# A change to a kernel

A Trainium2 kernel in raw Bass. Each change is traced through the code before it is run; then its result is given, and at the end why.

## The inputs

From the reference program:

~~~python
kernel_name = 'mk_vit_tower_d1_tok_img512_r4_b5b8f3'
~~~

The reference program's inputs, by name, type and shape:

~~~text
x: float32 [64, 112, 112, 3]
L0_tok_conv_w: float32 [16, 16, 15, 128]
L0_tok_conv_b: float32 [128]
L0_tok_gamma: float32 [128]
L0_tok_beta: float32 [128]
L0_tok_dense_w: float32 [128, 128]
L0_tok_dense_b: float32 [128]
L0_attn_gamma: float32 [128]
L0_attn_w_qkv: float32 [128, 1536]
L0_attn_w_out: float32 [512, 128]
L0_ffn_Wg: float32 [128, 8]
L0_ffn_W1: float32 [8, 128, 512]
L0_ffn_b1: float32 [8, 512]
L0_ffn_W2: float32 [8, 512, 128]
L0_ffn_b2: float32 [8, 128]
~~~

## The kernel

This version passes the check below. Parts that the changes do not touch are left out, as marked.

~~~python
from contextlib import ExitStack
import numpy as np
import concourse.bass as bass
from concourse import mybir
F32 = mybir.dt.float32
F32R = mybir.dt.float32r
F16 = mybir.dt.float16
ALU = mybir.AluOpType
ACT = mybir.ActivationFunctionType
AX_X = mybir.AxisListType.X
D = 128
N = 49
IMAGES = 64
GROUPS = 8
GI = IMAGES // GROUPS
T = GI * N
TOKENS = IMAGES * N
PATCH, SIDE, CH = 16, 7, 3
K_CONV = 960
KC = 8
KP = K_CONV // KC
PARTS = 4
PC = KC // PARTS
PAIRS = 4
HD = 64
QT = T // 4
EXPERTS, DFF = 8, 512
FC = EXPERTS * DFF // D
W1_PART = EXPERTS * DFF // GROUPS
TAB = 64
LOG_SCALE = 2.0 ** 20
RMS_FLOOR = (1e-8 ** 2 / D) * 1e-5
C_IDENT, C_CENTRE, C_HEADS, C_HEADROWS, C_NEGID, C_COS, C_SIN = 0, 128, 256, 384, 512, 561, 610
C_WIDTH = C_SIN + 49
V_CONVB, V_GAMMA, V_BETA, V_DENSEB, V_ATTNG, V_B1, V_B2 = 0, 1, 2, 3, 4, 5, 37
V_WIDTH = 45
def vit_tower(nc, patches, shifted_w, vectors, dense_w, w_qkv, w_out, w_gate, w1, w2, consts, out):
    with ExitStack() as ctx:
        def sem(name):
            return ctx.enter_context(nc.semaphore(name))
        def sb(name, shape, dt=F32, scope=ctx):
            return scope.enter_context(nc.sbuf_tensor(name, shape, dt))
        psum = ctx.enter_context(nc.psum_tensor("psum", [128, 8, 512], F32))
# ... lines 44 to 69 left out
        with ExitStack() as own:
# ... lines 71 to 128 left out
            def _(sp):
                for c in range(PARTS):
                    sp.dma_start(shifts[:, c, :, :], shifted_w[:, c, :, :]).then_inc(shifts_in[c], 16)
                    sp.dma_start(patch[:, PC * c:PC * c + PC, :], patches[0, :, PC * c:PC * c + PC, :]).then_inc(patch_in[c], 16)
                sp.dma_start(qkv_raw, w_qkv).then_inc(qkv_in, 16)
                def next_patches(g):
                    for c in range(PARTS):
                        sp.wait_ge(conv_done, (g - 1) * (PARTS) + c + 1)
                        sp.dma_start(patch[:, PC * c:PC * c + PC, :],
                                     patches[bass.ds(g, 1), :, PC * c:PC * c + PC, :].rearrange("a p c t -> p (a c) t")).then_inc(patch_in[c], 16)
                next_patches(1)
                sp.dma_start(w1_raw, w1).then_inc(ffn_in, 16)
                with sp.Fori(2, GROUPS) as g:
                    next_patches(g)
            @block.scalar
            def _(act):
                act.preload_act_table_set("natural_log_exp_and_others")
                act.dma_start(vec[:, :], vectors).then_inc(small_in, 16)
                act.dma_start(const[:, :], consts).then_inc(small_in, 16)
                act.dma_start(dense_raw[:, :], dense_w).then_inc(small_in, 16)
                act.dma_start(wo_sb[:, :, :], w_out).then_inc(attn_in, 16)
                act.dma_start(wg_sb[:, :], w_gate).then_inc(attn_in, 16)
                def leave_conv(g):
                    act.wait_ge(conv_done, (g + 1) * (PARTS))
                    if not (isinstance(g, int) and g == 0):
                        act.wait_ge(var1_done, g)
                    nc.scalar.activation(square[:, :], Y, ACT.Square, bias=conv_bc[:, 0:1]).then_inc(y_out, 1)
                    if not (isinstance(g, int) and g == 0):
                        act.wait_ge(y_normed_done, g)
                    nc.scalar.activation(y[:, :], Y, ACT.Identity, bias=conv_bc[:, 0:1]).then_inc(y_out, 1)
                def norm1(g):
                    act.wait_ge(var1_done, g + 1)
                    nc.scalar.activation(log1[:, :], VAR1, ACT.Ln, bias=eps_conv).then_inc(log1_done, 1)
                    act.wait_ge(log1_done, g + 1)
                    nc.scalar.activation(rstd1[:, :], log1[:, :], ACT.Exp, scale=-0.5).then_inc(rstd1_done, 1)
                def leave_dense(g):
                    act.wait_ge(dense_done, 2 * g + 1)
                    nc.scalar.activation(square2[:, :], CENTRED, ACT.Square, bias=dense_bc[:, 0:1]).then_inc(square2_done, 1)
                    act.wait_ge(dense_done, 2 * g + 2)
                    nc.scalar.activation(residual[:, bass.ds(g * T, T)], PLAIN, ACT.Identity, bias=dense_b[:, 0:1]).then_inc(residual_done, 1)
                def norm2(g):
                    act.wait_ge(floored_done, g + 1)
                    nc.scalar.activation(log2[:, :], floored[:, :], ACT.Ln, scale=LOG_SCALE).then_inc(log2_done, 1)
                    act.wait_ge(log2_done, g + 1)
                    if not (isinstance(g, int) and g == 0):
                        act.wait_ge(normed_done, g)
                    nc.scalar.activation(rstd2[:, :], log2[:, :], ACT.Exp, scale=-0.5, bias=ln_shift).then_inc(rstd2_done, 1)
                def split_w1(i):
                    here = bass.ds(i * W1_PART, W1_PART)
                    nc.scalar.activation(w1_hi[:, here], w1_raw[:, here], ACT.Copy).then_inc(w1_hi_done, 1)
                act.wait_ge(bias_ready, 3)
                leave_conv(0)
                norm1(0)
                act.wait_ge(qkv_steps, 1)
                nc.scalar.activation(wqk_hi[:, 0, :], qkv_raw[:, 0:8 * D], ACT.Copy).then_inc(qkv_hi_done, 1)
                nc.scalar.activation(wv_hi[:, :], qkv_raw[:, 8 * D:12 * D], ACT.Copy).then_inc(qkv_hi_done, 1)
                leave_conv(1)
                leave_dense(0)
                act.wait_ge(ffn_in, 16)
                split_w1(0)
                with act.Fori(2, GROUPS) as g:
                    norm2(g - 2)
                    norm1(g - 1)
                    split_w1(g - 1)
                    leave_conv(g)
                    leave_dense(g - 1)
                norm2(GROUPS - 2)
                norm1(GROUPS - 1)
                split_w1(GROUPS - 1)
                leave_dense(GROUPS - 1)
                norm2(GROUPS - 1)
# ... lines 200 to 240 left out
                def scale1(g):
                    dve.wait_ge(rstd1_done, g + 1)
                    dve.wait_ge(y_out, 2 * g + 2)
                    if not (isinstance(g, int) and g == 0):
                        dve.wait_ge(dense_done, 2 * g)
                    nc.vector.tensor_tensor(y_normed[:, :], y[:, :], rstd1[:, :], ALU.mult).then_inc(y_normed_done, 1)
# ... lines 247 to 269 left out
            def _(pool):
                for t in (k_hi, k_lo, *v_hi, *v_lo):
                    nc.gpsimd.memset(t[:, :, :, :].bitcast(F32), 0.0).then_inc(kv_fill, 1)
                pool.wait_ge(qkv_in, 16)
                pool.wait_ge(small_in, 48)
                nc.gpsimd.tensor_scalar(qkv_raw, qkv_raw, vec[:, V_ATTNG:V_ATTNG + 1], None, ALU.mult).then_inc(qkv_steps, 1)
                pool.wait_ge(qkv_hi_done, 2)
                nc.gpsimd.tensor_tensor(wv_lo[:, :], qkv_raw[:, 8 * D:12 * D], wv_hi[:, :].bitcast(F32), ALU.subtract).then_inc(qkv_steps, 1)
                nc.gpsimd.tensor_tensor(wqk_lo[:, 0, :], qkv_raw[:, 0:8 * D], wqk_hi[:, 0, :].bitcast(F32), ALU.subtract).then_inc(qkv_steps, 1)
                with pool.Fori(0, GROUPS) as i:
                    pool.wait_ge(w1_hi_done, i + 1)
                    here = bass.ds(i * W1_PART, W1_PART)
                    nc.gpsimd.tensor_tensor(w1_lo[:, here], w1_raw[:, here], w1_hi[:, here].bitcast(F32), ALU.subtract).then_inc(qkv_steps, 1)
            @block.tensor
            def _(pe):
                def conv(g, first, last):
                    if first == 0 and not (isinstance(g, int) and g == 0):
                        pe.wait_ge(y_out, 2 * g)
                    for c in range(first, last):
                        if c % PC == 0:
                            pe.wait_ge(patch_in[c // PC], 16 * g + 16)
                            if isinstance(g, int) and g == 0:
                                pe.wait_ge(conv_ready, c // PC + 1)
                        mm = pe.matmul(Y, conv_w[:, c, :], patch[:, c, :], start=(c == 0), stop=(c == KC - 1))
                        if c % PC == PC - 1:
                            mm.then_inc(conv_done, 1)
                def variance1(g):
                    pe.wait_ge(y_out, 2 * g + 1)
                    if not (isinstance(g, int) and g == 0):
                        pe.wait_ge(log1_done, g)
                    pe.matmul(VAR1, ones_mean[:, :], square[:, :], start=True, stop=True).then_inc(var1_done, 1)
                def dense(g):
                    pe.wait_ge(y_normed_done, g + 1)
                    if not (isinstance(g, int) and g == 0):
                        pe.wait_ge(normed_done, g)
                    pe.matmul(CENTRED, dense_c[:, :], y_normed[:, :], start=True, stop=True).then_inc(dense_done, 1)
                    if not (isinstance(g, int) and g == 0):
                        pe.wait_ge(residual_done, g)
                    pe.matmul(PLAIN, dense_g[:, :], y_normed[:, :], start=True, stop=True).then_inc(dense_done, 1)
                def variance2(g):
                    pe.wait_ge(square2_done, g + 1)
                    if not (isinstance(g, int) and g == 0):
                        pe.wait_ge(floored_done, g)
                    pe.matmul(VAR2, ones_mean[:, :], square2[:, :], start=True, stop=True).then_inc(var2_done, 1)
                conv(0, 0, KC)
                pe.wait_ge(dense_ready, 1)
                pe.matmul(BIAS[:, 0:1], centre, vec[:, V_CONVB:V_CONVB + 1], start=True, stop=True)
                pe.matmul(BIAS[:, 1:2], dense_raw[:, :], vec[:, V_BETA:V_BETA + 1], start=True, stop=True).then_inc(bias_mm, 1)
                pe.wait_ge(bias_ready, 2)
                pe.matmul(BIAS[:, 2:3], centre, dense_b[:, :], start=True, stop=True).then_inc(bias_mm, 1)
                pe.wait_ge(fills, 5)
                conv(1, 0, 3)
                variance1(0)
                conv(1, 3, KC)
                dense(0)
                with pe.Fori(2, GROUPS) as g:
                    conv(g, 0, 1)
                    variance2(g - 2)
                    conv(g, 1, 3)
                    variance1(g - 1)
                    conv(g, 3, KC)
                    dense(g - 1)
                variance2(GROUPS - 2)
                variance1(GROUPS - 1)
                dense(GROUPS - 1)
                variance2(GROUPS - 1)
        with ExitStack() as own:
# ... lines 337 to 402 left out
            WIDE = N + 1
            BANK_QK, BANK_SCORES, BANK_V = (RING, RING + 1), RING + 2, RING + 2
            K, Q = 0, 1
            V_ITEMS = GROUPS * GI // 2
            def images(tile, width=N):
                return tile[:, 0:GI * width].rearrange("p (b n) -> p b n", b=GI)
            def before(g, j, back):
                return (g, j - back) if j >= back else (g - 1, j - back + PAIRS)
            def v_item(g, j, odd):
                return (g, j + 1, odd) if j < 3 else (g + 1, 0, 1 - odd)
            def known(g):
                return isinstance(g, int)
            def exists(pair_or_group):
                g = pair_or_group[0] if isinstance(pair_or_group, tuple) else pair_or_group
                return not known(g) or 0 <= g < GROUPS
            LAST = GROUPS - 1
            def out_bank(g):
                return RING + 1 if known(g) and g == LAST else X0
            def spread_bank(g, i):
                if known(g) and g >= LAST - 1:
                    return ((RING, RING + 2), (LG, OUT))[g - (LAST - 1)][i]
                return X0
            FIRST, PAST = 3, GROUPS - 1
# ... lines 426 to 438 left out
            def _(pe):
                def project(g, j, odd, side):
                    n = PAIRS * g + j
                    if j == 0 and side == K:
                        pe.wait_ge(x_lo_done, g + 1)
                    for swapped in range(2):
                        if side == Q:
                            pe.wait_ge(term_done[swapped], n + 1)
                        elif not (known(g) and n == 0):
                            pe.wait_ge(term_done[2 + swapped], n)
                        at = ((1 - side) * PAIRS + j) * D
                        hi, lo = wqk_hi[:, swapped, at:at + D], wqk_lo[:, swapped, at:at + D]
                        to = images(psum[:, BANK_QK[swapped], :], WIDE)
                        pe.matmul(to, hi, x_hi[odd][:, :, 0:WIDE], start=True, stop=False)
                        pe.matmul(to, hi, x_lo[odd][:, :, 0:WIDE], start=False, stop=False)
                        pe.matmul(to, lo, x_hi[odd][:, :, 0:WIDE], start=False, stop=True).then_inc(proj_done, 1)
                def values(g, p, odd):
                    pe.wait_ge(x_lo_done, g + 1)
# ... lines 457 to 466 left out
                    pe.matmul(to, lo, wv_hi[:, :], start=False, stop=False)
                    pe.matmul(to, hi, wv_lo[:, :], start=False, stop=True).then_inc(values_done, 1)
                def scores(g, j):
                    n = PAIRS * g + j
                    pe.wait_ge(qk_hi_done, 3 * n + 3)
                    pe.wait_ge(v_lo_done, min(n + 3, V_ITEMS) if known(g) else n + 3)
                    pe.ldweights(headrows[:, :], tile_position=(0, 0))
                    to = psum[:, BANK_SCORES, :]
# ... lines 475 to 481 left out
                def logits(g, j):
                    n = PAIRS * g + j
                    pe.wait_ge(neg_done, n + 1)
                    pe.wait_ge(low_k_done, 2 * n + 2)
                    pe.wait_ge(low_q_done, n + 1)
                    if not (known(g) and n == 0):
                        pe.wait_ge(prob_done, 2 * n)
                    pe.matmul(psum[:, LG, 0:T], heads_r[:, :], neg_max[:, j % 2, :], start=True, stop=False)
                    for b in range(GI):
                        to = psum[:, LG, b * N:b * N + N]
                        qs = slice(b * N, b * N + N)
                        pe.matmul(to, k_hi[:, j, b, :], q_hi[:, j, qs], start=False, stop=False)
                        pe.matmul(to, k_hi[:, j, b, :], q_lo[:, j, qs], start=False, stop=False)
                        mm = pe.matmul(to, k_lo[:, j, b, :], q_hi[:, j, qs], start=False, stop=(b == GI - 1))
                    mm.then_inc(logits_done, 1)
                def weigh(g, j, odd):
                    n = PAIRS * g + j
                    pe.wait_ge(prob_lo_done, n + 1)
                    if not (known(g) and n == 0):
                        pe.wait_ge(log_den_done, n)
                    pe.matmul(psum[:, DEN, 0:T], headrows[:, :], prob_hi[:, j % 2, :], start=True, stop=False)
                    pe.matmul(psum[:, DEN, 0:T], headrows[:, :], prob_lo[:, j % 2, :], start=False, stop=True).then_inc(den_done, 1)
                    if j == 0:
                        pe.wait_ge(v_lo_done, GI // 2 * (g + 1))
                    if not (known(g) and n == 0):
                        pe.wait_ge(heads_done, n)
                    for b in range(GI):
                        to = psum[:, OUT, b * N:b * N + N]
                        ps = slice(b * N, b * N + N)
                        pe.matmul(to, v_hi[odd][:, b, j, :], prob_hi[:, j % 2, ps], start=True, stop=False)
                        pe.matmul(to, v_hi[odd][:, b, j, :], prob_lo[:, j % 2, ps], start=False, stop=False)
                        mm = pe.matmul(to, v_lo[odd][:, b, j, :], prob_hi[:, j % 2, ps], start=False, stop=True)
                    mm.then_inc(pv_done, 1)
                def project_out(g, j):
                    pe.wait_ge(heads_done, PAIRS * g + j + 1)
                    if j == 0 and not (known(g) and (g == 0 or g == LAST)):
                        pe.wait_ge(log3_done, g)
                    mm = pe.matmul(psum[:, out_bank(g), 0:T], wo_sb[:, j, :], heads_out[:, j, :], start=(j == 0), stop=(j == PAIRS - 1))
                    if j == PAIRS - 1:
                        mm.then_inc(attn_done, 1)
                def centre_h(g):
                    pe.wait_ge(h1_done, g + 1)
                    if not (known(g) and g == 0):
                        pe.wait_ge(top_done, g)
                    pe.matmul(psum[:, X1, 0:T], centre, residual[:, bass.ds(g * T, T)], start=True, stop=True).then_inc(centre_done, 1)
                def variance3(g):
                    pe.wait_ge(square3_done, g + 1)
                    if not (known(g) and g == 0):
                        pe.wait_ge(scales_done, min(2 * g, 2 * (LAST - 1)) if known(g) else 2 * g)
                    if known(g) and g == LAST:
                        pe.wait_ge(log3_done, g)
                    pe.matmul(psum[:, X0, 0:T], ones_mean[:, :], square3[:, :], start=True, stop=True).then_inc(var3_done, 1)
                def router(g):
                    pe.wait_ge(ffn_x_done, g + 1)
                    for t in range(4):
                        mm = pe.matmul(psum[0:QT, X1, 8 * t:8 * t + 8], ffn_x[:, t * QT:t * QT + QT], wg_sb[:, :], start=True, stop=True)
                    mm.then_inc(router_done, 1)
                def spread(g, i):
                    pe.wait_ge(diag_done, 2 * g + i + 1)
                    if i and not (known(g) and g >= LAST - 1):
                        pe.wait_ge(scales_done, 2 * g + 1)
                    elif not (known(g) and g >= LAST - 1):
                        pe.wait_ge(h1_done, g + 2)
                    pe.matmul(psum[:, spread_bank(g, i), 0:T], ones[0:QT, :], weight_diag[:, 4 * i:4 * i + 4, :], start=True, stop=True).then_inc(spread_done, 1)
                def slot(g, j, odd):
                    out_proj = j == 3 and exists(g - 1) and not (known(g) and g > LAST)
                    if exists(g):
                        project(g, j, odd, K)
                    if out_proj:
                        project_out(g - 1, 0)
                    if exists(g) and exists(v_item(g, j, odd)):
                        values(*v_item(g, j, odd))
                    if out_proj:
                        project_out(g - 1, 1)
                    if exists(before(g, j, 2)):
                        logits(*before(g, j, 2))
                    if j == 1 and exists(g - 3):
                        spread(g - 3, 1)
                    if out_proj:
                        project_out(g - 1, 2)
                    if exists(g):
                        project(g, j, odd, Q)
                    if exists(before(g, j, 3)):
                        weigh(*before(g, j, 3), odd if j >= 3 else 1 - odd)
                    if exists(before(g, j, 1)):
                        scores(*before(g, j, 1))
                    if out_proj:
                        project_out(g - 1, 3)
                    if j == 0 and exists(g - 2):
                        centre_h(g - 2)
                    if j == 0 and exists(g - 3):
                        spread(g - 3, 0)
                    if j == 1 and exists(g - 2):
                        variance3(g - 2)
                    if j == 2 and exists(g - 2):
                        router(g - 2)
                    if known(g) and g > LAST:
                        project_out(LAST, j)
# ... lines 580 to 591 left out
            def _(act):
                def high_x(g, odd):
                    if not (known(g) and g < 2):
                        act.wait_ge(proj_done, 4 * PAIRS * (g - 1))
                        act.wait_ge(values_done, GI // 2 * (g - 1))
                    nc.scalar.activation(x_hi[odd][:, :, 0:N], normed[:, bass.ds(g * T, T)].rearrange("p (b n) -> p b n", b=GI),
                                         ACT.Copy).then_inc(x_hi_done, 1)
                def high_q(g, j):
                    act.wait_ge(rope_done, 2 * (PAIRS * g + j) + 2)
                    nc.scalar.activation(q_hi[:, j, :], q_sum[:, j % 2, :], ACT.Copy).then_inc(qk_hi_done, 1)
                def high_k(g, j):
                    n = PAIRS * g + j
# ... lines 604 to 606 left out
                    for h in range(2):
                        rows = slice(TAB * h, TAB * h + TAB)
                        nc.scalar.activation(k_hi[rows, j, :, TAB * h:TAB * h + N],
                                             images(k_sum[rows, j % 2, :]), ACT.Copy).then_inc(qk_hi_done, 1)
                def high_values(g, p, odd):
                    act.wait_ge(values_done, GI // 2 * g + p + 1)
                    if not (known(g) and g < 2):
                        act.wait_ge(pv_done, PAIRS * (g - 1))
                    for b in range(2):
                        for h in range(2):
                            src = psum[TAB * b:TAB * b + N, BANK_V, :].rearrange("p (j h d) -> p j h d", j=PAIRS, h=2)
                            nc.scalar.activation(v_hi[odd][TAB * h:TAB * h + N, 2 * p + b, :, HD * h:HD * h + HD],
                                                 src[:, :, h, :], ACT.Copy).then_inc(v_hi_done, 1)
                def exponent(g, j):
                    n = PAIRS * g + j
                    act.wait_ge(logits_done, n + 1)
                    if not (known(g) and n < 2):
                        act.wait_ge(prob_lo_done, n - 1)
                    nc.scalar.activation(prob[:, j % 2, :], psum[:, LG, 0:T], ACT.Exp, scale=HD ** -0.5).then_inc(prob_done, 1)
                    if not (known(g) and n < 2):
                        act.wait_ge(pv_done, n - 1)
                    nc.scalar.activation(prob_hi[:, j % 2, :], psum[:, LG, 0:T], ACT.Exp, scale=HD ** -0.5).then_inc(prob_done, 1)
                def inverse(g, j):
                    n = PAIRS * g + j
                    act.wait_ge(den_done, n + 1)
                    if not (known(g) and n == 0):
                        act.wait_ge(heads_done, n)
                    nc.scalar.activation(inv_den[:, :], psum[:, DEN, 0:T], ACT.Ln).then_inc(log_den_done, 1)
                    act.wait_ge(log_den_done, n + 1)
                    nc.scalar.activation(inv_den[:, :], inv_den[:, :], ACT.Exp, scale=-1.0).then_inc(inv_done, 1)
                def square_h(g):
                    act.wait_ge(centre_done, g + 1)
                    if not (known(g) and g == 0):
                        act.wait_ge(ffn_x_done, g)
                    nc.scalar.activation(square3[:, :], psum[:, X1, 0:T], ACT.Square).then_inc(square3_done, 1)
                def norm3(g):
                    act.wait_ge(var3_done, g + 1)
                    nc.scalar.activation(rstd3[:, :], psum[:, X0, 0:T], ACT.Ln, bias=eps_ln).then_inc(log3_done, 1)
                    act.wait_ge(log3_done, g + 1)
                    nc.scalar.activation(rstd3[:, :], rstd3[:, :], ACT.Exp, scale=-0.5).then_inc(rstd3_done, 1)
                def router_ratio(g):
                    act.wait_ge(small_done, 4 * g + 1)
                    nc.scalar.activation(ratio[:, :], gap[:, :], ACT.Exp).then_inc(ratio_done, 1)
                def keep_input(g):
                    act.wait_ge(ffn_x_done, g + 1)
                    nc.scalar.activation(normed[:, bass.ds(g * T, T)], ffn_x[:, :], ACT.Copy).then_inc(ffn_in_done, 1)
                def keep_scales(g, i):
                    act.wait_ge(spread_done, 2 * g + i + 1)
                    nc.scalar.activation(scales[:, bass.ds(g, 1), i * T:i * T + T], psum[:, spread_bank(g, i), 0:T].unsqueeze(1), ACT.Copy).then_inc(scales_done, 1)
                def slot(g, j, odd):
                    if exists(before(g, j, 1)):
# ... lines 658 to 692 left out
            def _(dve):
                def low_x(g, odd):
                    dve.wait_ge(x_hi_done, g + 1)
                    if not (known(g) and g < 2):
                        dve.wait_ge(proj_done, 4 * PAIRS * (g - 1))
                        dve.wait_ge(values_done, GI // 2 * (g - 1))
                    nc.vector.tensor_tensor(x_lo[odd][:, :, 0:N], normed[:, bass.ds(g * T, T)].rearrange("p (b n) -> p b n", b=GI),
                                            x_hi[odd][:, :, 0:N].bitcast(F32), ALU.subtract).then_inc(x_lo_done, 1)
                def rope(g, j, side):
                    n = PAIRS * g + j
                    for i, table in ((2 * side, cos), (2 * side + 1, sin)):
                        dve.wait_ge(proj_done, 4 * n + i + 1)
                        if not (known(g) and n == 0):
                            dve.wait_ge(rope_done, 2 * n - 1 + side)
                        nc.vector.tensor_tensor(images(term[:, i, :]), images(psum[:, BANK_QK[i % 2], :], WIDE)[:, :, 0:N], table,
                                                ALU.mult).then_inc(term_done[i], 1)
# ... lines 709 to 716 left out
                def row_maximum(g, j):
                    n = PAIRS * g + j
                    dve.wait_ge(scores_done, n + 1)
                    if not (known(g) and n < 2):
                        dve.wait_ge(neg_done, n - 1)
                    nc.vector.tensor_reduce(row_max[:, j % 2, :], images(psum[:, BANK_SCORES, :]), AX_X, ALU.max).then_inc(max_done, 1)
                def low_prob(g, j):
                    n = PAIRS * g + j
                    dve.wait_ge(prob_done, 2 * n + 2)
                    if not (known(g) and n < 2):
                        dve.wait_ge(pv_done, n - 1)
                    nc.vector.tensor_tensor(prob_lo[:, j % 2, :], prob[:, j % 2, :], prob_hi[:, j % 2, :], ALU.subtract).then_inc(prob_lo_done, 1)
                def normalise(g, j):
                    n = PAIRS * g + j
                    dve.wait_ge(inv_done, n + 1)
                    dve.wait_ge(pv_done, n + 1)
                    if j == 0 and not (known(g) and g == 0):
                        dve.wait_ge(attn_done, g)
                    nc.vector.tensor_tensor(heads_out[:, j, :], psum[:, OUT, 0:T], inv_den[:, :], ALU.mult).then_inc(heads_done, 1)
                def add_residual(g):
                    dve.wait_ge(attn_done, g + 1)
                    here = residual[:, bass.ds(g * T, T)]
                    nc.vector.tensor_tensor(here, psum[:, out_bank(g), 0:T], here, ALU.add).then_inc(h1_done, 1)
                def norm_ffn(g):
                    dve.wait_ge(rstd3_done, g + 1)
                    if not (known(g) and g == 0):
                        dve.wait_ge(ffn_in_done, g)
                    nc.vector.tensor_tensor(ffn_x[:, :], psum[:, X1, 0:T], rstd3[:, :], ALU.mult).then_inc(ffn_x_done, 1)
                def router_top(g):
                    for t in range(4):
                        done = nc.vector.max(out=top[:, t, :], in_=psum[0:QT, X1, 8 * t:8 * t + 8])
                    done.then_inc(top_done, 1)
                    dve.wait_ge(top_done, g + 1)
                    nc.vector.tensor_tensor(gap[:, :], top[:, :, 1], top[:, :, 0], ALU.subtract).then_inc(small_done, 1)
                def weights_sum(g):
                    dve.wait_ge(ratio_done, g + 1)
                    nc.vector.tensor_scalar(den2[:, :], ratio[:, :], 1.0, None, ALU.add).then_inc(small_done, 1)
                def weights_first(g):
                    dve.wait_ge(small_done, 4 * g + 2)
                    nc.vector.reciprocal(weight[:, 0, :], den2[:, :]).then_inc(small_done, 1)
                def weights_second(g):
                    dve.wait_ge(small_done, 4 * g + 3)
                    nc.vector.tensor_tensor(weight[:, 1, :], weight[:, 0, :], ratio[:, :], ALU.mult).then_inc(small_done, 1)
                def weights_diag(g, i):
                    dve.wait_ge(small_done, 4 * g + 4)
                    nc.vector.tensor_tensor(weight_diag[:, 4 * i:4 * i + 4, :], weight[:, i, :].unsqueeze(2).broadcast_to([QT, 4, QT]),
                                            ident[0:QT, 0:QT].unsqueeze(1).broadcast_to([QT, 4, QT]), ALU.mult).then_inc(diag_done, 1)
                def router_weights(g):
                    weights_sum(g)
                    weights_first(g)
                    weights_second(g)
                    weights_diag(g, 0)
                    weights_diag(g, 1)
                def slot(g, j, odd):
                    weigh_last = j == 0 and exists(g - 3)
                    if weigh_last:
                        weights_sum(g - 3)
                    if exists(g):
                        rope(g, j, K)
                    if weigh_last:
                        weights_first(g - 3)
                    if exists(before(g, j, 3)):
                        low_prob(*before(g, j, 3))
                    if weigh_last:
                        weights_second(g - 3)
                    if j == 3 and exists(g - 2):
                        dve.wait_ge(router_done, g - 1)
                    if exists(g - 1):
                        normalise(g - 1, j)
                    if j == 0 and exists(g - 2):
                        add_residual(g - 2)
                    if weigh_last:
                        weights_diag(g - 3, 0)
                    if j == 1 and exists(g - 3):
                        weights_diag(g - 3, 1)
                    if j == 1 and exists(g + 1):
                        low_x(g + 1, 1 - odd)
                    if j == 2 and exists(g - 2):
                        norm_ffn(g - 2)
                    if j == 3 and exists(g - 2):
                        router_top(g - 2)
                    if exists(g) and exists(v_item(g, j, odd)):
                        low_values(*v_item(g, j, odd))
                    if exists(g):
                        rope(g, j, Q)
                    if exists(before(g, j, 1)):
                        row_maximum(*before(g, j, 1))
                for t in (*x_hi, *x_lo):
                    nc.vector.memset(t[:, :, N:TAB].bitcast(F32), 0.0).then_inc(x_fill, 1)
                low_x(0, 0)
# ... lines 807 to 814 left out
            @block.gpsimd
            def _(pool):
                def rope_sum(g, j, side):
                    n = PAIRS * g + j
                    if not (known(g) and n < 2):
                        pool.wait_ge(low_k_done, 2 * (n - 1))
                        pool.wait_ge(low_q_done, n - 1)
                    pool.wait_ge(term_done[2 * side], n + 1)
                    pool.wait_ge(term_done[2 * side + 1], n + 1)
                    to = (k_sum, q_sum)[side]
                    nc.gpsimd.tensor_tensor(to[:, j % 2, :], term[:, 2 * side, :], term[:, 2 * side + 1, :], ALU.add).then_inc(rope_done, 1)
                def low_k(g, j):
                    n = PAIRS * g + j
                    for h in range(2):
                        rows = slice(TAB * h, TAB * h + TAB)
                        pool.wait_ge(qk_hi_done, 3 * n + 1 + h)
                        if h:
                            pool.wait_ge(low_k_done, 2 * n + 1)
                        nc.gpsimd.tensor_tensor(k_lo[rows, j, :, TAB * h:TAB * h + N], images(k_sum[rows, j % 2, :]),
                                                k_hi[rows, j, :, TAB * h:TAB * h + N], ALU.subtract).then_inc(low_k_done, 1)
                    pool.wait_ge(low_k_done, 2 * n + 2)
                def low_q(g, j):
                    n = PAIRS * g + j
                    pool.wait_ge(rope_done, 2 * n + 2)
                    pool.wait_ge(qk_hi_done, 3 * n + 3)
                    nc.gpsimd.tensor_tensor(q_lo[:, j, :], q_sum[:, j % 2, :], q_hi[:, j, :], ALU.subtract).then_inc(low_q_done, 1)
                def negate(g, j):
                    n = PAIRS * g + j
                    pool.wait_ge(max_done, n + 1)
                    if not (known(g) and n < 2):
                        pool.wait_ge(logits_done, n - 1)
                    nc.gpsimd.tensor_tensor(neg_max[:, j % 2, :].rearrange("p (b n) -> p b n", b=GI),
                                            row_max[:, j % 2, :].unsqueeze(2).broadcast_to([128, GI, N]), neg_id, ALU.mult).then_inc(neg_done, 1)
                def slot(g, j):
                    if exists(before(g, j, 2)):
                        negate(*before(g, j, 2))
                    if exists(before(g, j, 1)):
                        low_q(*before(g, j, 1))
                    if exists(g):
                        rope_sum(g, j, K)
                    if exists(before(g, j, 1)):
                        low_k(*before(g, j, 1))
                    if exists(g):
                        rope_sum(g, j, Q)
                for j in range(PAIRS):
                    slot(0, j)
                with pool.Fori(1, GROUPS) as g:
                    for j in range(PAIRS):
                        slot(g, j)
                slot(GROUPS, 0)
                slot(GROUPS, 1)
        two.close()
        with ExitStack() as own:
            DEPTH = 4
            LEAD = 4
            f_hi = sb("f_hi", [128, TOKENS], F32R, own)
            f_lo = sb("f_lo", [128, TOKENS], F32R, own)
            w2_sb = sb("w2_sb", [128, FC, D], F32, own)
            scaled = sb("scaled", [128, DEPTH, 2 * T], F32, own)
            act_out = sb("act_out", [128, DEPTH, 2 * T], F32, own)
            hidden = sb("hidden", [128, DEPTH, T], F32, own)
            result = sb("result", [128, 2, T], F32, own)
            W2_PARTS = 8
            w2_in = [sem(f"w2_in{i}") for i in range(W2_PARTS)]
            f_hi_done = sem("f_hi_done")
            f_split = sem("f_split")
            up_done = sem("up_done")
            scaled_done = sem("scaled_done")
            gelu_done = sem("gelu_done")
            hidden_done = sem("hidden_done")
            down_done = sem("down_done")
            result_done = sem("result_done")
            stored = sem("stored")
            SUM = 7
            block = own.enter_context(nc.Block())
            @block.tensor
            def _(pe):
                def up(g, c):
                    n = FC * g + c
                    if c == 0:
                        pe.wait_ge(f_split, g + 1)
                    if not (isinstance(g, int) and n < DEPTH):
                        pe.wait_ge(scaled_done, n - DEPTH + 1)
                    xs = bass.ds(g * T, T)
                    to = psum[:, c % DEPTH, 0:T]
                    ws = slice(c * D, c * D + D)
                    pe.matmul(to, w1_hi[:, ws], f_hi[:, xs], start=True, stop=False)
                    pe.matmul(to, w1_hi[:, ws], f_lo[:, xs], start=False, stop=False)
                    pe.matmul(to, w1_lo[:, ws], f_hi[:, xs], start=False, stop=True).then_inc(up_done, 1)
                def down(g, c):
                    pe.wait_ge(hidden_done, FC * g + c + 1)
                    if isinstance(g, int) and g == 0 and c % (FC // W2_PARTS) == 0:
                        pe.wait_ge(w2_in[c // (FC // W2_PARTS)], 16)
                    if c == 0 and not (isinstance(g, int) and g == 0):
                        pe.wait_ge(result_done, g)
                    pe.matmul(psum[:, SUM, 0:T], w2_sb[:, c, :], hidden[:, c % DEPTH, :],
                              start=(c == 0), stop=(c == FC - 1)).then_inc(down_done, 1)
                for c in range(LEAD):
                    up(0, c)
                for c in range(LEAD, FC):
                    up(0, c)
                    down(0, c - LEAD)
                pe.wait_ge(w2_in[W2_PARTS - 1], 16)
                with pe.Fori(1, GROUPS) as g:
                    for c in range(FC):
                        up(g, c)
                        if c < LEAD:
                            down(g - 1, FC - LEAD + c)
                        else:
                            down(g, c - LEAD)
                for c in range(FC - LEAD, FC):
                    down(GROUPS - 1, c)
            @block.vector
            def _(dve):
                def split(g):
                    here = bass.ds(g * T, T)
                    nc.vector.tensor_copy(f_hi[:, here], normed[:, here]).then_inc(f_hi_done, 1)
                    dve.wait_ge(f_hi_done, g + 1)
                    nc.vector.tensor_tensor(f_lo[:, here], normed[:, here], f_hi[:, here].bitcast(F32), ALU.subtract).then_inc(f_split, 1)
                def scale(g, c):
                    n = FC * g + c
                    dve.wait_ge(up_done, n + 1)
                    if not (isinstance(g, int) and n < DEPTH):
                        dve.wait_ge(gelu_done, n - DEPTH + 1)
                    nc.vector.tensor_tensor(scaled[:, c % DEPTH, :].rearrange("p (i t) -> p i t", i=2),
                                            psum[:, c % DEPTH, 0:T].unsqueeze(1).broadcast_to([128, 2, T]),
                                            scales[:, bass.ds(g, 1), :].rearrange("p a (i t) -> p (a i) t", i=2),
                                            ALU.mult).then_inc(scaled_done, 1)
                def finish(g):
                    dve.wait_ge(down_done, FC * (g + 1))
                    if not (isinstance(g, int) and g == 0):
                        dve.wait_ge(stored, 16 * g)
                    nc.vector.scalar_tensor_tensor(out=result[:, 0, :], in0=psum[:, SUM, 0:T], scalar=b2_sum,
                                                   in1=residual[:, bass.ds(g * T, T)], op0=ALU.add, op1=ALU.add).then_inc(result_done, 1)
                split(0)
                for c in range(FC):
                    scale(0, c)
                    if c == FC // 2:
                        split(1)
                with dve.Fori(1, GROUPS - 1) as g:
                    for c in range(FC):
                        if c == LEAD:
                            finish(g - 1)
                        scale(g, c)
                        if c == FC // 2:
                            split(g + 1)
                last = GROUPS - 1
                for c in range(FC):
                    if c == LEAD:
                        finish(last - 1)
                    scale(last, c)
                finish(last)
            @block.scalar
            def _(act):
                def gelu(g, c):
                    n = FC * g + c
                    act.wait_ge(scaled_done, n + 1)
                    if not (isinstance(g, int) and n < DEPTH):
                        act.wait_ge(hidden_done, n - DEPTH + 1)
                    nc.scalar.activation(act_out[:, c % DEPTH, :], scaled[:, c % DEPTH, :], ACT.Gelu,
                                         bias=vec[:, V_B1 + c:V_B1 + c + 1]).then_inc(gelu_done, 1)
                act.preload_act_table(ACT.Gelu)
                for c in range(FC):
                    gelu(0, c)
                with act.Fori(1, GROUPS) as g:
                    for c in range(FC):
                        gelu(g, c)
            @block.gpsimd
            def _(pool):
                def add(g, c):
                    n = FC * g + c
                    pool.wait_ge(gelu_done, n + 1)
                    if not (isinstance(g, int) and n < DEPTH):
                        pool.wait_ge(down_done, n - DEPTH + 1)
                    nc.gpsimd.tensor_tensor(hidden[:, c % DEPTH, :], act_out[:, c % DEPTH, 0:T], act_out[:, c % DEPTH, T:2 * T],
                                            ALU.add).then_inc(hidden_done, 1)
                for c in range(FC):
                    add(0, c)
                with pool.Fori(1, GROUPS) as g:
                    for c in range(FC):
                        add(g, c)
            @block.sync
            def _(sp):
                for i in range(W2_PARTS):
                    part = slice(i * FC // W2_PARTS, (i + 1) * FC // W2_PARTS)
                    sp.dma_start(w2_sb[:, part, :], w2[:, part, :]).then_inc(w2_in[i], 16)
                with sp.Fori(0, GROUPS) as g:
                    sp.wait_ge(result_done, g + 1)
                    sp.dma_start(out[:, bass.ds(g * T, T)], result[:, 0, :]).then_inc(stored, 16)
                sp.wait_ge(stored, 16 * GROUPS)
# ... lines 1005 to 1020 left out
def _patch_order():
    return [(a, b) for a in range(-1, PATCH + 1) for b in range(-1, PATCH + 1)
            if not (a in (-1, PATCH) and b in (-1, PATCH))]
# ... lines 1024 to 1033 left out
def _layout_conv(w):
    out = np.zeros((5, PATCH + 2, PATCH + 2, CH, D), w.dtype)
    w = w.reshape(PATCH, PATCH, 5, CH, D)
    for s, (dy, dx) in enumerate(((0, 0), (0, -1), (0, 1), (-1, 0), (1, 0))):
        out[s, 1 + dy:1 + dy + PATCH, 1 + dx:1 + dx + PATCH] = w[:, :, s]
    order = np.array(_patch_order()) + 1
    out = out[:, order[:, 0], order[:, 1]].reshape(5, PARTS, PC, KP, D)
    return np.ascontiguousarray(out.transpose(3, 1, 0, 2, 4).reshape(KP, PARTS, 5, PC * D))
def kernel(x, L0_tok_conv_w, L0_tok_conv_b, L0_tok_gamma, L0_tok_beta, L0_tok_dense_w, L0_tok_dense_b,
# ... lines 1043 to 1045 left out
    def arr(a):
        return np.asarray(a)
# ... lines 1048 to 1067 left out
    ins = [nc.dram_tensor(f"in_{k}", v.shape, mybir.dt.from_np(v.dtype), kind="ExternalInput").ap() for k, v in arrays.items()]
    out = nc.dram_tensor("out_0", (D, TOKENS), F32, kind="ExternalOutput").ap()
# ... lines 1070 to 1074 left out
~~~

## The check

Each version is built for the chip and then run in the instruction-level simulator with its race detector on. The run must end, and the outputs must be finite and agree with the reference within bounds. A version can fail by a data race, a semaphore race, a deadlock, NaN or inf, wrong values, a read of memory that it has not written, or a refusal by the build. The simulator fills memory that was never written with NaN and refuses most reads of bytes that still belong to an earlier tile.

## Change 1, to the kernel above

~~~diff
--- before.py
+++ after.py
@@ -555,12 +555,12 @@
                         project_out(g - 1, 1)
                     if exists(before(g, j, 2)):
                         logits(*before(g, j, 2))
-                    if j == 1 and exists(g - 3):
-                        spread(g - 3, 1)
                     if out_proj:
                         project_out(g - 1, 2)
                     if exists(g):
                         project(g, j, odd, Q)
+                    if j == 1 and exists(g - 3):
+                        spread(g - 3, 1)
                     if exists(before(g, j, 3)):
                         weigh(*before(g, j, 3), odd if j >= 3 else 1 - odd)
                     if exists(before(g, j, 1)):
@@ -773,6 +773,8 @@
                         weights_sum(g - 3)
                     if exists(g):
                         rope(g, j, K)
+                    if j == 1 and exists(g - 3):
+                        weights_diag(g - 3, 1)
                     if weigh_last:
                         weights_first(g - 3)
                     if exists(before(g, j, 3)):
@@ -787,8 +789,6 @@
                         add_residual(g - 2)
                     if weigh_last:
                         weights_diag(g - 3, 0)
-                    if j == 1 and exists(g - 3):
-                        weights_diag(g - 3, 1)
                     if j == 1 and exists(g + 1):
                         low_x(g + 1, 1 - odd)
                     if j == 2 and exists(g - 2):
@@ -866,13 +866,19 @@
         two.close()
         with ExitStack() as own:
             DEPTH = 4
-            LEAD = 4
+            HIDDEN = 8
+            LEAD = 6
+            SPLIT_EVERY = 4
             f_hi = sb("f_hi", [128, TOKENS], F32R, own)
             f_lo = sb("f_lo", [128, TOKENS], F32R, own)
             w2_sb = sb("w2_sb", [128, FC, D], F32, own)
             scaled = sb("scaled", [128, DEPTH, 2 * T], F32, own)
             act_out = sb("act_out", [128, DEPTH, 2 * T], F32, own)
-            hidden = sb("hidden", [128, DEPTH, T], F32, own)
+            hidden = sb("hidden", [128, HIDDEN, T], F32, own)
+            hidden_hi = sb("hidden_hi", [128, 2, T], F32R, own)
+            hidden_lo = sb("hidden_lo", [128, 2, T], F32R, own)
+            w2_hi = sb("w2_hi", [128, FC // SPLIT_EVERY, D], F32R, own)
+            w2_lo = sb("w2_lo", [128, FC // SPLIT_EVERY, D], F32R, own)
             result = sb("result", [128, 2, T], F32, own)
             W2_PARTS = 8
             w2_in = [sem(f"w2_in{i}") for i in range(W2_PARTS)]
@@ -882,10 +888,19 @@
             scaled_done = sem("scaled_done")
             gelu_done = sem("gelu_done")
             hidden_done = sem("hidden_done")
+            w2_hi_done = sem("w2_hi_done")
+            w2_lo_done = sem("w2_lo_done")
+            hidden_hi_done = sem("hidden_hi_done")
+            hidden_lo_done = sem("hidden_lo_done")
             down_done = sem("down_done")
             result_done = sem("result_done")
             stored = sem("stored")
             SUM = 7
+            HIGH_LAG, LOW_LAG = 3, 4
+            def in_parts(c):
+                return c % SPLIT_EVERY == SPLIT_EVERY - 1
+            def part_count(g, c):
+                return FC // SPLIT_EVERY * g + c // SPLIT_EVERY
             block = own.enter_context(nc.Block())
             @block.tensor
             def _(pe):
@@ -902,19 +917,30 @@
                     pe.matmul(to, w1_hi[:, ws], f_lo[:, xs], start=False, stop=False)
                     pe.matmul(to, w1_lo[:, ws], f_hi[:, xs], start=False, stop=True).then_inc(up_done, 1)
                 def down(g, c):
+                    if c == 0 and not (isinstance(g, int) and g == 0):
+                        pe.wait_ge(result_done, g)
+                    to = psum[:, SUM, 0:T]
+                    if in_parts(c):
+                        part = part_count(g, c)
+                        if isinstance(g, int) and g == 0:
+                            pe.wait_ge(w2_lo_done, part + 1)
+                        pe.wait_ge(hidden_lo_done, part + 1)
+                        w = c // SPLIT_EVERY
+                        pe.matmul(to, w2_hi[:, w, :], hidden_hi[:, w % 2, :], start=False, stop=False)
+                        pe.matmul(to, w2_hi[:, w, :], hidden_lo[:, w % 2, :], start=False, stop=False)
+                        pe.matmul(to, w2_lo[:, w, :], hidden_hi[:, w % 2, :], start=False, stop=(c == FC - 1)).then_inc(down_done, 1)
+                        return
                     pe.wait_ge(hidden_done, FC * g + c + 1)
                     if isinstance(g, int) and g == 0 and c % (FC // W2_PARTS) == 0:
                         pe.wait_ge(w2_in[c // (FC // W2_PARTS)], 16)
-                    if c == 0 and not (isinstance(g, int) and g == 0):
-                        pe.wait_ge(result_done, g)
-                    pe.matmul(psum[:, SUM, 0:T], w2_sb[:, c, :], hidden[:, c % DEPTH, :],
-                              start=(c == 0), stop=(c == FC - 1)).then_inc(down_done, 1)
+                    pe.matmul(to, w2_sb[:, c, :], hidden[:, c % HIDDEN, :], start=(c == 0), stop=False).then_inc(down_done, 1)
                 for c in range(LEAD):
                     up(0, c)
                 for c in range(LEAD, FC):
                     up(0, c)
                     down(0, c - LEAD)
                 pe.wait_ge(w2_in[W2_PARTS - 1], 16)
+                pe.wait_ge(w2_lo_done, FC // SPLIT_EVERY)
                 with pe.Fori(1, GROUPS) as g:
                     for c in range(FC):
                         up(g, c)
@@ -940,29 +966,48 @@
                                             psum[:, c % DEPTH, 0:T].unsqueeze(1).broadcast_to([128, 2, T]),
                                             scales[:, bass.ds(g, 1), :].rearrange("p a (i t) -> p (a i) t", i=2),
                                             ALU.mult).then_inc(scaled_done, 1)
+                def low_w2(w):
+                    dve.wait_ge(w2_hi_done, w + 1)
+                    c = SPLIT_EVERY * w + SPLIT_EVERY - 1
+                    nc.vector.tensor_tensor(w2_lo[:, w, :], w2_sb[:, c, :], w2_hi[:, w, :].bitcast(F32), ALU.subtract).then_inc(w2_lo_done, 1)
+                def low_hidden(g, c):
+                    part = part_count(g, c)
+                    dve.wait_ge(hidden_hi_done, part + 1)
+                    if not (isinstance(g, int) and part < 2):
+                        dve.wait_ge(down_done, FC * g + c - 2 * SPLIT_EVERY + 1)
+                    at = c // SPLIT_EVERY % 2
+                    nc.vector.tensor_tensor(hidden_lo[:, at, :], hidden[:, c % HIDDEN, :], hidden_hi[:, at, :].bitcast(F32), ALU.subtract).then_inc(hidden_lo_done, 1)
                 def finish(g):
                     dve.wait_ge(down_done, FC * (g + 1))
                     if not (isinstance(g, int) and g == 0):
                         dve.wait_ge(stored, 16 * g)
                     nc.vector.scalar_tensor_tensor(out=result[:, 0, :], in0=psum[:, SUM, 0:T], scalar=b2_sum,
                                                    in1=residual[:, bass.ds(g * T, T)], op0=ALU.add, op1=ALU.add).then_inc(result_done, 1)
+                def chunk(g, c):
+                    scale(g, c)
+                    if isinstance(g, int) and g == 0 and c % SPLIT_EVERY == 2:
+                        low_w2(c // SPLIT_EVERY)
+                    at = c - LOW_LAG
+                    if in_parts(at % FC) and not (isinstance(g, int) and g == 0 and at < 0):
+                        low_hidden(g if at >= 0 else g - 1, at % FC)
                 split(0)
                 for c in range(FC):
-                    scale(0, c)
+                    chunk(0, c)
                     if c == FC // 2:
                         split(1)
                 with dve.Fori(1, GROUPS - 1) as g:
                     for c in range(FC):
                         if c == LEAD:
                             finish(g - 1)
-                        scale(g, c)
+                        chunk(g, c)
                         if c == FC // 2:
                             split(g + 1)
                 last = GROUPS - 1
                 for c in range(FC):
                     if c == LEAD:
                         finish(last - 1)
-                    scale(last, c)
+                    chunk(last, c)
+                low_hidden(last, FC - 1)
                 finish(last)
             @block.scalar
             def _(act):
@@ -973,20 +1018,38 @@
                         act.wait_ge(hidden_done, n - DEPTH + 1)
                     nc.scalar.activation(act_out[:, c % DEPTH, :], scaled[:, c % DEPTH, :], ACT.Gelu,
                                          bias=vec[:, V_B1 + c:V_B1 + c + 1]).then_inc(gelu_done, 1)
+                def high_w2(w):
+                    c = SPLIT_EVERY * w + SPLIT_EVERY - 1
+                    act.wait_ge(w2_in[c // (FC // W2_PARTS)], 16)
+                    nc.scalar.activation(w2_hi[:, w, :], w2_sb[:, c, :], ACT.Copy).then_inc(w2_hi_done, 1)
+                def high_hidden(g, c):
+                    part = part_count(g, c)
+                    act.wait_ge(hidden_done, FC * g + c + 1)
+                    if not (isinstance(g, int) and part < 2):
+                        act.wait_ge(down_done, FC * g + c - 2 * SPLIT_EVERY + 1)
+                    nc.scalar.activation(hidden_hi[:, c // SPLIT_EVERY % 2, :], hidden[:, c % HIDDEN, :], ACT.Copy).then_inc(hidden_hi_done, 1)
+                def chunk(g, c):
+                    gelu(g, c)
+                    if isinstance(g, int) and g == 0 and c % SPLIT_EVERY == 0:
+                        high_w2(c // SPLIT_EVERY)
+                    at = c - HIGH_LAG
+                    if in_parts(at % FC) and not (isinstance(g, int) and g == 0 and at < 0):
+                        high_hidden(g if at >= 0 else g - 1, at % FC)
                 act.preload_act_table(ACT.Gelu)
                 for c in range(FC):
-                    gelu(0, c)
+                    chunk(0, c)
                 with act.Fori(1, GROUPS) as g:
                     for c in range(FC):
-                        gelu(g, c)
+                        chunk(g, c)
+                high_hidden(GROUPS - 1, FC - 1)
             @block.gpsimd
             def _(pool):
                 def add(g, c):
                     n = FC * g + c
                     pool.wait_ge(gelu_done, n + 1)
-                    if not (isinstance(g, int) and n < DEPTH):
-                        pool.wait_ge(down_done, n - DEPTH + 1)
-                    nc.gpsimd.tensor_tensor(hidden[:, c % DEPTH, :], act_out[:, c % DEPTH, 0:T], act_out[:, c % DEPTH, T:2 * T],
+                    if not (isinstance(g, int) and n < HIDDEN):
+                        pool.wait_ge(down_done, n - HIDDEN + 1)
+                    nc.gpsimd.tensor_tensor(hidden[:, c % HIDDEN, :], act_out[:, c % DEPTH, 0:T], act_out[:, c % DEPTH, T:2 * T],
                                             ALU.add).then_inc(hidden_done, 1)
                 for c in range(FC):
                     add(0, c)
~~~

### Trace

1. The hunks in diff order, without judgement.
   - PE `slot`, second block: `spread(g - 3, 1)` moves from before to after `project(g, j, odd, Q)`. It touches bank X0, `diag_done`, `scales_done` and `spread_done`.
   - DVE `slot`: `weights_diag(g - 3, 1)` moves up to just after `rope(g, j, K)`. It touches `weight_diag[:, 4:8]`.
   - Third block allocation: `HIDDEN = 8`, `LEAD = 6`, a deeper `hidden`, new `hidden_hi/lo` with two slots each, new `w2_hi/lo` with eight rows each.
   - Four new semaphores, the lags 3 and 4, and the helpers `in_parts` and `part_count`.
   - PE `down`: three F32R matmuls for c % 4 == 3, bank 7, and a wait on `w2_lo_done` before the loop.
   - DVE: `low_w2`, `low_hidden`, `chunk`. ACT: `high_w2`, `high_hidden`, `chunk`. Pool: `add` uses eight slots.

2. Does the moved spread still own X0? It waits `scales_done` 2g'+1 with g' = g-3, so half 0 has been copied out. `variance3(g - 2)` still follows it in the slot and waits `scales_done` 2(g-2), which is 2g'+2, so half 1 has been copied out. `project_out` runs only at j == 3 in ordinary groups. For g > LAST, `project` and `out_proj` are absent, so the order there does not change.

3. Can the longer delay of the spread make a cycle? Only `project(g, 1, Q)` is newly ahead of it. That waits `term_done[0]` and `term_done[1]` at n+1, from `rope(g, 1, K)`, which is ahead of the moved diag on DVE. The rope needs `proj_done` of project K and `rope_done` 2n-1, which Pool supplies in slot n-1. Nothing there needs the ACT copy of this spread. ACT's slot order is left out, but no ACT increment from this slot is needed by project Q, so the path is free.

4. Is `weight_diag` half 1 overwritten under a spread that still reads it? In slot (g,1), `rope(g, 1, K)` waits `proj_done` 4n+2. Those matmuls follow spread(g-4,1) of slot (g-1,1), and matmuls complete in program order according to the Trainium skill's TensorE page.
   - Slot 8: `normalise(7, 0)` waits `pv_done` 29, issued in PE slot (7,3), after spread(4,1).
   - Tail, `weights_diag(6, 1)`: `normalise(7, 3)` waits `pv_done` 32, from PE slot (8,2), after spread(5,1).
   - Tail, `weights_diag(7, 1)`: `norm_ffn(7)` waits `rstd3_done` 8, which follows variance3(7), itself after spread(6,1).
   
   The diag's input is guarded by `small_done, 4 * g + 4`. Each case has an ordering wait.

5. Space. `hidden` grows by 4*392*4 = 6272 B, the two hidden parts add 6272 B and the two weight parts 8192 B, in all 20736 B. The visible third-block residents are residual and normed 25088, scales 25088, w1_hi/lo 32768, consts and vec 2816, f_hi/lo 25088, w2_sb 16384, scaled and act_out 25088, hidden 12544, result 3136, new parts 14464: 182464 B. About 30 KB remain below the usable 208 KiB. Some allocations are left out, so the full total cannot be formed.

6. Who writes the weight parts? `high_w2(w)` at ACT chunk 4w reads c = 4w+3 and waits `w2_in[w]`, whose DMA fills rows 4w to 4w+3. `low_w2(w)` at DVE chunk 4w+2 waits `w2_hi_done` w+1. PE waits `w2_lo_done` part+1, with part = w in group 0, and covers later groups by the wait for 8. That last increment comes at DVE chunk 30 of group 0. Up(0,30) has been issued before PE stops, and scale(0,30) needs gelu 26, which needs add 22 and so down 14. It is reachable.

7. The `hidden` ring. `add` n writes slot n % 8 after `down_done` n-7, meaning chunk n-8 is done. For a part chunk the readers are ACT and DVE, not PE. The chain is `high_hidden`, `hidden_hi_done`, `low_hidden`, `hidden_lo_done`, down. Hence down(n-8) completing implies both reads ended. `act_out` keeps its `hidden_done` n-3 guard.

8. The two-slot parts. Part p uses slot p % 2. Both writers wait `down_done` n-7, so part p-2 has been consumed. First trips: c = 3 and 7 need no wait; c = 11 waits 4, which is chunk 3 done. Middle: g = 1, c = 3 waits 32+3-7 = 28, chunk 27 done, and chunk 27 used slot 0 (27//4 = 6), as chunk 35 does (part 8). PE's `w % 2` agrees, because eight parts per group is even.

9. Boundary indices. ACT: `at = c - 3`, so part work comes at c = 2, 6, ..., 30. At c = 2 it is chunk 31 of g-1, skipped in group 0. DVE: c = 3, 7, ..., 31, with c = 3 again chunk 31 of g-1. ACT's last group does 27 at c = 30 and 31 after the loop. DVE does 27 at c = 31 and then `low_hidden(last, FC - 1)` before `finish(last)`. All 64 parts occur once on each engine, and PE's tail runs downs 26 to 31.

10. Does LEAD 6 with four banks hang? up(n) waits scale n-4, already issued without needing down(n-6). Then down(n-6), if a part, needs DVE chunk n-2 and ACT chunk n-3. Those need up(n-2) and gelu(n-3), both reachable since up(n) has been issued. ACT's part wait is for down(m-8), which PE runs after up(m-2), before ACT reaches chunk m+3. The wait by Pool for down(n-8) needs `low_hidden(n-8)` at DVE chunk n-4, whose scale needs gelu n-8, not add n. There is no closed chain.

11. Group turn. PE runs down(g-1,31) at c = 5. Its low part comes at DVE chunk (g,3), ahead of `finish(g - 1)` at c = 6, which waits `down_done` 32g. PE at c = 6 issues up(g,6), needing only scale(g,2), then down(g,0) waits `result_done` g. Bank 7 is therefore read before the next `start`, with no overlap of DVE and PE there. On DVE's side scale(g,5) needs up(g,5), which precedes down(g-1,31), so nothing blocks.

12. Numbers and legality. Chunk 0 is never a part, so `start=(c == 0)` opens the bank. Chunk 31 is always one, so `stop=(c == FC - 1)` closes it on its last matmul. Plain F32 and F32R matmuls both accumulate in fp32 PSUM over the same 392 columns and 128 partitions. hi*hi + hi*lo + lo*hi drops only lo*lo. The F32R tiles are written as F32R by ACT and DVE, and DVE operands are F32 views starting at partition 0. Would Copy upset the Gelu table? The Trainium skill's ScalarE page says copy is filler in every set.

13. Semaphores: each new one has one incrementing engine, and waits are monotone counts. Four more are small against the 256 on the core, of which some are reserved, although part of the count is left out.

14. Weighing. No traced place leaves an access unordered or a wait unmet. The riskiest new access is the rewrite of `hidden_hi` two parts later, closed by `act.wait_ge(down_done, FC * g + c - 2 * SPLIT_EVERY + 1)`. What remains is unseen space use and register pressure in the loops. The forecast is a pass.

Verdict before the run: it passes the check (chance of passing: 88 in 100).

### Result

The version passed the check.

## Why change 1 passed

A near version read memory that it had not written, or went out of bounds:

~~~text
RuntimeError: Attempt to read data for sbuf tensor w2_hi (id: 82) accessed memory that's potentially conflicting with
  - q_sum (line 42, 
~~~

From that version to this one:

~~~diff
--- before.py
+++ after.py
@@ -941,4 +941,5 @@
                     down(0, c - LEAD)
                 pe.wait_ge(w2_in[W2_PARTS - 1], 16)
+                pe.wait_ge(w2_lo_done, FC // SPLIT_EVERY)
                 with pe.Fori(1, GROUPS) as g:
                     for c in range(FC):
@@ -985,8 +986,8 @@
                 def chunk(g, c):
                     scale(g, c)
+                    if isinstance(g, int) and g == 0 and c % SPLIT_EVERY == 2:
+                        low_w2(c // SPLIT_EVERY)
                     at = c - LOW_LAG
                     if in_parts(at % FC) and not (isinstance(g, int) and g == 0 and at < 0):
-                        if isinstance(g, int) and g == 0:
-                            low_w2(at // SPLIT_EVERY)
                         low_hidden(g if at >= 0 else g - 1, at % FC)
                 split(0)
@@ -1030,8 +1031,8 @@
                 def chunk(g, c):
                     gelu(g, c)
+                    if isinstance(g, int) and g == 0 and c % SPLIT_EVERY == 0:
+                        high_w2(c // SPLIT_EVERY)
                     at = c - HIGH_LAG
                     if in_parts(at % FC) and not (isinstance(g, int) and g == 0 and at < 0):
-                        if isinstance(g, int) and g == 0:
-                            high_w2(at // SPLIT_EVERY)
                         high_hidden(g if at >= 0 else g - 1, at % FC)
                 act.preload_act_table(ACT.Gelu)
~~~

The easiest place to break was row 7 of `w2_hi` and `w2_lo`, which only chunk 31 uses. `down(0, 31)` is issued inside the PE loop as `down(g - 1, FC - LEAD + c)` at c = 5, where g is no longer an int, so its own wait on `w2_lo_done` is skipped.

The version makes row 7 at ACT chunk 28 (`high_w2(c // SPLIT_EVERY)`, c % 4 == 0) and DVE chunk 30 (c % 4 == 2). `pe.wait_ge(w2_lo_done, FC // SPLIT_EVERY)` holds PE for all eight rows before the loop.

The near version called both helpers with `at // SPLIT_EVERY`, only for integer g == 0. There the last part index is 27, at ACT chunk 30 and DVE chunk 31, so w ends at 6. Index 31 of group 0 comes up only inside the loop, where the guard is false. Row 7 was never written. The message names `w2_hi` over bytes of `q_sum`, a tile of the closed second block. The reader is likely the PE matmul `w2_hi[:, w, :]` with w = 7.

The rule, from the check, is that the simulator refuses most reads of bytes that still belong to an earlier tile. The near version's PE had no wait for eight rows; a wait alone would never have been met.

On a chip. No chip run of this version is shown, and a pass in the simulator leaves that open.

The trace in hindsight. The forecast was right. Step 6 decided it: it placed the last weight increment at DVE chunk 30 of group 0 and tied the wait for 8 to the later downs. Step 9 counted the parts that lag across the group boundary. Steps 3, 5 and 13 rested partly on left-out lines: ACT's slot order, the full space total and the semaphore count. The pass settles the build's space doubt and, for this run, the cycle doubts of steps 3 and 10. Step 14 ranked the `hidden_hi` rewrite as the riskiest access, while the near version broke at the weight rows that step 6 had closed.

To carry over. When one-time preparation is tied to a lagged index in a peeled first group, list every index it reaches there; the last one may fall into the loop, where the `isinstance(g, int)` guard drops both the write and the consumer's wait.
